# A change to a kernel

A Trainium2 kernel in raw Bass. Each change is traced through the code before it is run; then its result is given, and at the end why.

## The inputs

From the reference program:

~~~python
kernel_name = 'mk_conv_attn_hybrid_d4_conv_nhwc96_r4_de6c17'
~~~

The reference program's inputs, by name, type and shape:

~~~text
x: float32 [32, 56, 56, 24]
L0_conv_ln1_g: float32 [24]
L0_conv_ln1_b: float32 [24]
L0_conv_wq: float32 [24, 24]
L0_conv_wk: float32 [24, 24]
L0_conv_wv: float32 [24, 24]
L0_conv_wo: float32 [24, 24]
L0_conv_bo: float32 [24]
L0_conv_w1: float32 [24, 96]
L0_conv_b1: float32 [96]
L0_conv_w2: float32 [96, 24]
L0_conv_b2: float32 [24]
L0_conv_ln2_g: float32 [24]
L0_conv_ln2_b: float32 [24]
L1_conv_ln_w: float32 [24]
L1_conv_ln_b: float32 [24]
L1_conv_w_in: float32 [24, 96]
L1_conv_b_in: float32 [96]
L1_conv_conv_w: float32 [3, 3, 48, 24]
L1_conv_conv_b: float32 [24]
L2_attn_w1: float32 [48, 24]
L2_attn_bn1_gamma: float32 [48]
L2_attn_bn1_beta: float32 [48]
L2_attn_bn1_mean: float32 [48]
L2_attn_bn1_var: float32 [48]
L2_attn_r: float32 [48, 48]
L2_attn_i: float32 [48, 48]
L2_attn_rb: float32 [48]
L2_attn_ib: float32 [48]
L2_attn_w2: float32 [24, 48]
L2_attn_bn2_gamma: float32 [24]
L2_attn_bn2_beta: float32 [24]
L2_attn_bn2_mean: float32 [24]
L2_attn_bn2_var: float32 [24]
L2_ffn_W1: float32 [96, 24]
L2_ffn_b1: float32 [96]
L2_ffn_W2: float32 [24, 96]
L2_ffn_b2: float32 [24]
L3_attn_w1: float32 [48, 24]
L3_attn_bn1_gamma: float32 [48]
L3_attn_bn1_beta: float32 [48]
L3_attn_bn1_mean: float32 [48]
L3_attn_bn1_var: float32 [48]
L3_attn_r: float32 [48, 48]
L3_attn_i: float32 [48, 48]
L3_attn_rb: float32 [48]
L3_attn_ib: float32 [48]
L3_attn_w2: float32 [24, 48]
L3_attn_bn2_gamma: float32 [24]
L3_attn_bn2_beta: float32 [24]
L3_attn_bn2_mean: float32 [24]
L3_attn_bn2_var: float32 [24]
L3_ffn_W1: float32 [96, 24]
L3_ffn_b1: float32 [96]
L3_ffn_W2: float32 [24, 96]
L3_ffn_b2: float32 [24]
~~~

## The kernel

This version passes the check below. Parts that the changes do not touch are left out, as marked.

~~~python
import numpy as np
from contextlib import ExitStack
import concourse.bass as bass
from concourse import mybir
from concourse.alu_op_type import AluOpType as ALU
F32 = mybir.dt.float32
F16 = mybir.dt.float16
F8 = mybir.dt.float8e5
ACT = mybir.ActivationFunctionType
AX = mybir.AxisListType
B, HW, C = 32, 56, 24
NTOK = HW * HW
QI = 4
NQ = B // QI
RW = 32
WS, SHIFT, NH, DH = 7, 3, 3, 8
L = WS * WS
NW = HW // WS
TW = NW * L
HID = 96
HC = HID // RW
CI = 48
TR = 8
TT = TR * HW
NT = HW // TR
EPS = 1e-5
BIG = 1e30
AHEAD = 6
PAIR = 2 * CI
VW = DH + 1
PADL = 64
STEPS = NW * NW // 2
SIDE = PADL + L
HEADS_OF = [(0, 1), (2, 0), (1, 2)]
PADW = HW + 2
KEEP = [("center", 128), ("variance", 128), ("hmask", 3), ("wo", 128),
        ("bo", 1), ("b2", 1), ("cb", 1), ("f3", 2 * HW)]
NBN = 2 * (QI * CI + 2 * RW + 1)
RAW = [("d1", 128), ("d2", 128), ("wq", 128), ("wk", 128), ("wv", 3 * QI * 2 * VW), ("w1", HC * 128),
       ("win", CI), ("d3", RW), ("conv", 9 * RW), ("m28", QI * CI), ("block", QI),
       ("gamma", NBN), ("beta", NBN), ("mean", NBN), ("var", NBN),
       ("mix1_0", QI * CI), ("mix1_1", QI * CI), ("mix2_0", 2 * RW), ("mix2_1", 2 * RW),
       ("ffn1_0", HC * 128), ("ffn1_1", HC * 128), ("ffn2_0", HC * 128), ("ffn2_1", HC * 128),
       ("fb", 2 * (HC + 1)), ("w2", HC * 128),
       ("f1", 2 * HW), ("R0", PAIR), ("R1", PAIR), ("E0", 8 * PAIR), ("E1", 8 * PAIR)]
def offsets(table):
    at, out = 0, {}
    for name, n in table:
        out[name] = (at, n)
        at += n
    return out, at
KEEP_AT, KEEP_N = offsets(KEEP)
RAW_AT, RAW_N = offsets(RAW)
RAW_LOADED = RAW_AT["w2"][0]
LN_WIN1, LN_WIN2, LN_CONV, LN_FIRST = 0, 1, 2, 7
def LN_MIX(l):
    return 3 + 2 * l
def LN_FFN(l):
    return 4 + 2 * l
GROUPS, GROUP_ROWS = 2, HW // 2
CHUNKS = 4
CR = GROUP_ROWS // CHUNKS
CW = CR * HW
LAST_OF = [3, NT - 1]
MIX_OF = [(0, 3), (3, NT)]
FFN_SLOTS = NT + 3
def _tile_order():
    order = [(LN_WIN2, i) for i in range(NW)] + [(LN_CONV, 0), (LN_CONV, 1)]
    order += [(LN_CONV, i) for i in range(2, NT)] + [(LN_MIX(0), i) for i in range(NT)]
    for l in range(2):
        for s in range(FFN_SLOTS):
            if s < NT:
                order.append((LN_FFN(l), s))
            if l == 0 and 0 <= s - 2 < NT:
                order.append((LN_MIX(1), s - 2))
            if l == 1 and s < NW:
                order.append((LN_WIN1, s))
    return order
LN_ORDER = _tile_order()
LN_N = len(LN_ORDER)
LN_AT = {t: k for k, t in enumerate(LN_ORDER)}
LN_AT.update({(LN_FIRST, i): i - NW for i in range(NW)})
def ln_count(q, k):
    return q * LN_N + NW + k + 1
def ln_width(which):
    return TW if which in (LN_FIRST, LN_WIN1, LN_WIN2) else TT
def two_before(k):
    return k >= 2 or -NW + 2 <= k < 0
def center_bank(k):
    which, i = LN_ORDER[k] if k >= 0 else (LN_FIRST, k + NW)
    if which in (LN_FIRST, LN_WIN2):
        return 4 + i % 4
    if which == LN_CONV:
        return 4 + i % 2
    if which == LN_MIX(0):
        return i % 2
    return {LN_MIX(1): 1, LN_WIN1: 1}.get(which, 0)
def variance_bank(k):
    which, i = LN_ORDER[k] if k >= 0 else (LN_FIRST, k + NW)
    if which in (LN_FIRST, LN_WIN2, LN_MIX(0)):
        return 2 + i % 2
    if which == LN_CONV:
        return 6 + i % 2
    return {LN_MIX(1): 3, LN_WIN1: 3}.get(which, 2)
def user_before(bank, k):
    same = [j for j in range(0 if k >= 0 else -NW, k) if bank(j) == bank(k)]
    return same[-1] if same else None
MLP_ORDER = [NW - 1] + list(range(NW - 1))
def rows_needed(i):
    return min((TR * i + TR - 1 - SHIFT) // WS, NW - 2) + 2
ST_H, ST_F1, ST_F2 = 0, 1, 2
ST_STEPS = [HW // 4, 2 * CI // 4, 2 * HW // 4, PAIR // 8, HW // 8, PAIR // 8, HW // 8, NT]
ST_FFN = 7
MIX_STEPS = sum(ST_STEPS[:ST_FFN])
LAYER_STEPS = sum(ST_STEPS)
def ST_I1(a):
    return 3 + 2 * a
def ST_I2(a):
    return 4 + 2 * a
def step_of(l, stage, j=0):
    return l * LAYER_STEPS + sum(ST_STEPS[:stage]) + j
def bank_of(n):
    return n % LAYER_STEPS % 8
def on_scalar(n):
    n %= LAYER_STEPS
    return n < MIX_STEPS and n % 2 == 0
def scalar_fills(n):
    return sum(on_scalar(i) for i in range(n))
def vector_fills(n):
    return n - scalar_fills(n)
FILLS = 2 * LAYER_STEPS
SC_FILLS, VE_FILLS = scalar_fills(FILLS), vector_fills(FILLS)
CHUNK = 6
def build_kernel(nc, x, keep, raw, g2, g4, out, nq=NQ):
    ctx = ExitStack()
    with ctx:
        def sb(name, shape, dt=F32):
            return ctx.enter_context(nc.sbuf_tensor(name, shape, dt))
        def sem(name):
            return ctx.enter_context(nc.semaphore(name))
        keep_sb = sb("keep_sb", [128, KEEP_N])
        g2_sb = sb("g2_sb", [121, HW, 3 * HW])
        turns = sb("turns", [121, 2, 2 * HW])
        terms = sb("terms", [121, 2, 2, CI])
        piece = sb("piece", [121, 2, CHUNK, 2 * HW])
        f1_all = nc.dram_tensor("f1_all", (2, 121, CI * 2 * HW), F32, kind="Internal").ap()
        spike = sb("spike", [128, 1])
        g4_sb = sb("g4_sb", [120, HW, HW])
        xw = sb("xw", [128, NTOK])
        xs = sb("xs", [128, NTOK])
        act_bias = sb("act_bias", [128, 2])
        sq = sb("sq", [128, 2, TT])
        lv = sb("lv", [128, 2, TT])
        rs = sb("rs", [128, 2, TT])
        wq = sb("wq", [128, 128])
        wk = sb("wk", [128, 128])
        wv = sb("wv", [128, 2, 2 * C])
        ident = sb("ident", [128, 128])
        spread = sb("spread", [128, 128])
        w1 = sb("w1", [128, HID])
        w2 = sb("w2", [HID, RW])
        wconv = sb("wconv", [128, 9, RW])
        mix1 = sb("mix1", [128, 2, QI * CI])
        mix2 = sb("mix2", [PAIR, 2, 2 * RW])
        ffn1 = sb("ffn1", [128, 2, HC, 128], F8)
        ffn2 = sb("ffn2", [128, 2, HC, 128], F8)
        fb8 = sb("fb8", [128, 2 * (HC + 1)], F8)
        fb = sb("fb", [128, 2 * (HC + 1)])
        bn_bias = sb("bn_bias", [128, 2])
        area_hz = sb("area_hz", [128, 2 * 64 * PAIR])
        area_ty = sb("area_ty", [128, HW * PAIR + NTOK + HW * 64])
        area_h, area_z = area_hz[:, 0:64 * PAIR], area_hz[:, 64 * PAIR:]
        area_t, area_y = area_ty[:, 0:HW * PAIR], area_ty[:, HW * PAIR:HW * PAIR + NTOK]
        xh = area_ty[:, HW * PAIR + NTOK:]
        ps = ctx.enter_context(nc.psum_tensor("ps", [128, 8, 512], F32))
        def K(name):
            at, n = KEEP_AT[name]
            return keep_sb[:, at:at + n]
        def R(name):
            at, n = RAW_AT[name]
            return area_h[:, at:at + n]
        xhc = xh[:, :].rearrange("p (w h) -> p w h", h=64)
        def part(area, at, *shape):
            n = int(np.prod(shape))
            v = area[:, at:at + n]
            if len(shape) == 2:
                v = v.rearrange("p (a b) -> p a b", b=shape[1])
            if len(shape) == 3:
                v = v.rearrange("p (a b c) -> p a b c", b=shape[1], c=shape[2])
            return v, at + n
        at = 0
        km, at = part(area_h, at, 2, NW, NH * L)
        qk, at = part(area_h, NTOK, 5, NW, PADL)
        qs, ks = qk[:, 0:2], qk[:, 2:5]
        mx, at = part(area_h, at, 2, 2 * NW * NH)
        mxt, at = part(area_h, at, 2, SIDE)
        assert at <= 64 * PAIR
        qm, at = part(area_t, 0, 3, NW, NH * L)
        pt, at = part(area_t, at, 2, 2, 6 * L)
        assert at <= HW * PAIR
        osb, at = part(area_y, 0, 2, TW)
        osn, at = part(area_y, at, 2, TW)
        lns, at = part(area_y, at, TW)
        rec, at = part(area_y, at, TW)
        assert at <= NTOK
        ring = area_z.rearrange("p (b u n) -> p b u n", b=2, n=NH * PADL)
        def value_blocks(b, jj):
            base = ring[64 * jj:64 * jj + L, b, :, 32 * jj:32 * jj + 1]
            return bass.AP(base.tensor, base.offset,
                           [*base.ap[0:1], [NH * PADL, 2 * NW], [PADL + DH, NH], [1, DH]])
        hid, _ = part(area_y, 0, 4, 2, TW)
        pad = area_t[:, 0:PADW * PADW].rearrange("p (h w) -> p h w", w=PADW)
        yc = area_y.rearrange("p (g j n) -> p g j n", g=GROUPS, j=QI)
        h1 = area_h[:, 0:CI * 120].rearrange("p (s w) -> p s w", w=120)
        f1s = area_z[:, 0:CI * 2 * HW].rearrange("p (s n) -> p s n", n=2 * HW)
        zz = [area.rearrange("p (s k) -> p s k", k=64) for area in (area_h, area_z)]
        vv = area_t[:, :].rearrange("p (n s) -> p n s", s=PAIR)
        tt = area_ty[:, 0:2 * HW * PAIR].rearrange("p (r k s) -> p r k s", r=2, s=PAIR)
        m29, _ = part(area_t, 0, QI * CI)
        yy = [area_y[:, :], area_h[:, 0:NTOK]]
        xq8 = area_t[:, 0:NTOK // 4].bitcast(F8)
        at = NTOK // 4
        a16 = area_t[:, at:at + HC * TT].bitcast(F16).rearrange("p (b m n) -> p b m n", b=2, m=HC)
        at += HC * TT
        r16 = area_t[:, at:at + HC * TT // 2].bitcast(F16).rearrange("p (m n) -> p m n", m=HC)
        at += HC * TT // 2
        hq8 = area_t[:, at:at + HC * TT // 2].bitcast(F8).rearrange("p (b m n) -> p b m n", b=2, m=HC)
        at += HC * TT // 2
        o16 = area_t[:, at:at + TT].bitcast(F16).rearrange("p (b n) -> p b n", b=2)
        at += TT
        p16 = area_t[:, at:at + TT // 2].bitcast(F16)
        assert at + TT // 2 <= HW * PAIR
        loaded, tables_loaded = sem("weights_loaded"), sem("transform_tables_loaded")
        x_loaded, w2_loaded = sem("x_loaded"), sem("down_weights_loaded")
        stored = sem("quad_stored")
        su_pe, su_ve, su_sc = sem("setup_product"), sem("setup_vector"), sem("setup_root")
        centered, squared, var_made, logged, root, normed = (
            sem("centered"), sem("squared"), sem("variance_made"), sem("variance_logged"),
            sem("inverse_deviation"), sem("tile_normed"))
        q_made, k_made, v_made = sem("q_made"), sem("k_made"), sem("v_made")
        q_kept, k_kept, v_kept = sem("q_kept"), sem("k_kept"), sem("v_kept")
        q_masked, k_masked = sem("q_masked_by_head"), sem("k_masked_by_head")
        scored, maxed = sem("scores_made"), sem("row_max")
        max_turned, max_kept, max_rows = sem("max_turned"), sem("turned_max_kept"), sem("max_rows_written")
        cross, exped, weighed = sem("turned_scores_made"), sem("probs_ready"), sem("values_weighed")
        out_kept, sum_spread, sum_logged, sum_inverted = (
            sem("pair_out_kept"), sem("sums_spread"), sem("sum_logged"), sem("sum_inverted"))
        out_normed, projected, attended = sem("out_normed"), sem("projected"), sem("attention_added")
        ring_ready, pads_ready = sem("value_ring_zeroed"), sem("mixer_pads_zeroed")
        up_made, geglu, down_made, mlp_added, reordered = (
            sem("mlp_up"), sem("gelu_done"), sem("mlp_down"), sem("mlp_added"), sem("tile_reordered"))
        border, conved, neg_exped, log1ped, sigmoided, silued, conv_moved, conv_added = (
            sem("border_zeroed"), sem("conv_made"), sem("conv_negative_exp"), sem("conv_log"),
            sem("conv_sigmoid"), sem("silu_done"), sem("silu_at_its_image"), sem("conv_added"))
        terms_loaded, table_made, table_stored = (
            sem("terms_loaded"), sem("table_product"), sem("table_stored"))
        table_loaded, m29_loaded = sem("table_loaded"), sem("spike_rows_loaded")
        extra, filled, sc_kept, ve_kept = (
            sem("input_pads_set"), sem("mixer_filled"), sem("mixer_kept_by_scalar"),
            sem("mixer_kept_by_vector"))
        f_up, f_half, f_relu, f_hid, f_down, f_out, f_bias, ffn_added = (
            sem("ffn_up"), sem("ffn_up_half"), sem("ffn_relu"), sem("ffn_hidden"), sem("ffn_down"),
            sem("ffn_down_half"), sem("ffn_biased"), sem("ffn_added"))
        passed_pe, passed_ve, passed_gp = sem("pe_passed"), sem("vector_passed"), sem("gpsimd_passed")
        N_WIN, N_SETUP_VE = 33, 34
        block = ctx.enter_context(nc.Block())
        @block.sync
        def _(sp):
            sp.dma_start(keep_sb[:, :], keep).then_inc(loaded, 16)
            sp.dma_start(area_h[:, 0:RAW_LOADED], raw[:, 0:RAW_LOADED]).then_inc(loaded, 16)
            sp.sem_inc(stored, 1)
            def load(q):
                sp.dma_start(xw[:, :], x[bass.ds(q, 1), :, :].rearrange("a p n -> (a p) n")
                             ).then_inc(x_loaded, 16)
            def store(q):
                sp.wait_ge(ffn_added, q * 2 * NT + 2 * NT)
                for j in range(QI):
                    sp.dma_start(out[bass.ds(q, 1), C * j:C * j + C, :].rearrange("a p n -> (a p) n"),
                                 xs[RW * j:RW * j + C, :]).then_inc(stored, 16)
            load(0)
            at = RAW_AT["m28"][0]
            sp.dma_start(m29[1:128, :], raw[0:127, at:at + QI * CI]).then_inc(m29_loaded, 16)
            sp.dma_start(m29[0:1, :], raw[127:128, at:at + QI * CI]).then_inc(m29_loaded, 16)
            for to, n, frm in ((0, HW, 0), (HW + 1, 64 - HW - 1, HW + 1), (64, HW, 0)):
                for u in range(2):
                    a, b = HW * u + frm, HW * u + frm + n
                    at = RAW_AT["f1"][0]
                    sp.dma_start(turns[to:to + n, u, :], raw[a:b, at:at + 2 * HW]).then_inc(terms_loaded, 16)
                    for l in range(2):
                        at = RAW_AT[f"R{l}"][0]
                        sp.dma_start(terms[to:to + n, l, u, :], raw[a:b, at:at + CI]).then_inc(terms_loaded, 16)
            for to in (HW, 64 + HW):
                for u in range(2):
                    sp.dma_start(turns[to:to + 1, u, :], g2[HW + u:HW + u + 1, 0, :]).then_inc(terms_loaded, 16)
                    for l in range(2):
                        at = RAW_AT[f"E{l}"][0] + PAIR * u
                        sp.dma_start(terms[to:to + 1, l, u, :], raw[0:1, at:at + CI]).then_inc(terms_loaded, 16)
            at = RAW_AT["w2"][0]
# ... lines 299 to 307 left out
            def load_table(q, l):
                sp.dma_start(f1s[0:121, :, :], f1_all[l].rearrange("p (s n) -> p s n", n=2 * HW)
                             ).then_inc(table_loaded, 16)
            def write_max_rows(q):
                for t in range(NW):
                    sp.wait_ge(max_kept, q * NW + t + 1)
                    sp.wait_ge(q_masked, q * NW + t + 1)
                    for j in range(QI):
                        g, jj = j // 2, j % 2
                        sp.dma_start(
                            qm[RW * j + 28:RW * j + 29, t % 3, :, :].rearrange("p w (h n) -> p (w h) n", n=L),
                            mxt[NW * NH * g:NW * NH * g + NW * NH, t % 2, PADL * jj:PADL * jj + L]
                        ).then_inc(max_rows, 16)
            def tables(q, between):
                sp.wait_ge(attended, q * NW + NW)
                sp.wait_ge(table_stored, 2 * CI // CHUNK * 16)
                load_table(q, 0)
                sp.wait_ge(reordered, q * NW + NW)
                between()
                sp.wait_ge(filled, q * FILLS + step_of(0, ST_I2(1)))
                load_table(q, 1)
# ... lines 329 to 338 left out
            def zero_ring():
                gp.memset(qk[:, :, :, L:PADL], 0.0)
                gp.memset(area_z, 0.0).then_inc(pads_ready, 1)
            def ones_in_ring():
                gp.sem_inc(passed_gp, 1)
                for jj in range(2):
                    r = slice(64 * jj, 64 * jj + L)
                    for h, c in ((0, 24), (1, 25), (2, 26), (0, 27)):
                        o = PADL * h + RW * jj + c
                        ins = gp.memset(ring[r, :, :, o:o + 1], 1.0)
                ins.then_inc(ring_ready, 1)
# ... lines 350 to 379 left out
            def input_pads():
                gp.memset(xhc[:, 1:HW, HW:64], 0.0)
                gp.memset(xhc[:, 0, HW + 1:64], 0.0)
                gp.tensor_copy(xhc[:, 0, HW:HW + 1], spike[:, :]).then_inc(extra, 1)
            def middle_pads(q, l):
                gp.wait_ge(filled, q * FILLS + step_of(l, ST_F2))
                gp.sem_inc(passed_gp, 1)
                for z in zz:
                    ins = gp.memset(z[:, :, HW:64], 0.0)
                ins.then_inc(pads_ready, 1)
# ... lines 390 to 447 left out
        def _(act):
            act.wait_ge(su_ve, 1)
            act.activation(R("var"), R("var"), ACT.Sqrt).then_inc(su_sc, 1)
            def square(q, which, i):
                k = LN_AT[which, i]
                w = ln_width(which)
                act.wait_ge(centered, ln_count(q, k))
                if two_before(k):
                    act.wait_ge(var_made, ln_count(q, k - 2))
                act.activation(sq[:, k % 2, 0:w], ps[:, center_bank(k), 0:w], ACT.Square
                               ).then_inc(squared, 1)
            def invert(q, which, i):
                k = LN_AT[which, i]
                w = ln_width(which)
                act.wait_ge(var_made, ln_count(q, k))
                act.activation(lv[:, k % 2, 0:w], ps[:, variance_bank(k), 0:w], ACT.Ln
                               ).then_inc(logged, 1)
                if two_before(k):
                    act.wait_ge(normed, ln_count(q, k - 2))
                act.wait_ge(logged, ln_count(q, k))
                act.activation(rs[:, k % 2, 0:w], lv[:, k % 2, 0:w], ACT.Exp, scale=-0.5
                               ).then_inc(root, 1)
            def norm(q, which):
                for i in range(NW + 1):
                    if i < NW:
                        square(q, which, i)
                    if i >= 1:
                        invert(q, which, i - 1)
# ... lines 476 to 518 left out
            def mlp(q):
                for u in range(2 * NW):
                    act.wait_ge(up_made, q * 2 * NW + u + 1)
                    if u >= 4:
                        act.wait_ge(down_made, q * NW + u // 2 - 1)
                    b = 2 * (u % 3)
                    act.activation(hid[0:HID, u % 4, :, :], ps[0:HID, b:b + 2, 0:TW], ACT.Gelu
                                   ).then_inc(geglu, 1)
            def conv(q):
                act.preload_act_table_set("natural_log_exp_and_others")
                square(q, LN_CONV, 0)
                for i in range(NT):
                    if i + 1 < NT:
                        square(q, LN_CONV, i + 1)
                    invert(q, LN_CONV, i)
                for g in range(GROUPS):
                    k = (q * GROUPS + g) * 2
# ... lines 536 to 554 left out
            def mixer(q, l):
                for st in range(ST_FFN):
                    for j in range(ST_STEPS[st]):
                        n = step_of(l, st, j)
                        if on_scalar(n):
                            act.wait_ge(filled, q * FILLS + n + 1)
                            dst, src = mixer_move(st, j, n)
                            act.activation(dst, src, ACT.Relu if st in (ST_H, ST_F2) else ACT.Copy
                                           ).then_inc(sc_kept, 1)
# ... lines 564 to 603 left out
        def _(ve):
            n_su = [0]
            def su(ins):
                n_su[0] += 1
                ins.then_inc(su_ve, 1)
                ve.wait_ge(su_ve, n_su[0])
# ... lines 610 to 657 left out
            def scale(q, which, i, o, **kw):
                k = LN_AT[which, i]
                w = ln_width(which)
                ve.wait_ge(root, ln_count(q, k))
                a, b = ps[:, center_bank(k), 0:w], rs[:, k % 2, 0:w]
                if len(o.shape) == 3:
                    a, b = (v.rearrange("p (h w) -> p h w", w=o.shape[2]) for v in (a, b))
                if kw:
                    ve.sem_inc(passed_ve, 1)
                ve.tensor_tensor(o, a, b, ALU.mult, **kw).then_inc(normed, 1)
            def scale_conv(q, i):
                scale(q, LN_CONV, i, pad[:, 1 + TR * i:1 + TR * i + TR, 1:1 + HW])
            def scale_windows(q, which, i):
                scale(q, which, i, xh[:, TW * i:TW * i + TW])
            def scale_mix(q, l, i):
                scale(q, LN_MIX(l), i,
                      xhc[:, :, TR * i:TR * i + TR].rearrange("p w h -> p h w"))
# ... lines 675 to 731 left out
            def mlp(q):
                for i in range(NW):
                    ve.wait_ge(down_made, q * NW + i + 1)
                    row = MLP_ORDER[i]
                    sl = slice(TW * row, TW * row + TW)
                    ve.scalar_tensor_tensor(xw[:, sl], ps[:, 6 + i % 2, 0:TW], K("b2"), xw[:, sl],
                                            ALU.add, ALU.add).then_inc(mlp_added, 1)
# ... lines 739 to 756 left out
            def mixer(q, l):
                for st in range(ST_FFN):
                    for j in range(ST_STEPS[st]):
                        n = step_of(l, st, j)
                        if not on_scalar(n):
                            ve.wait_ge(filled, q * FILLS + n + 1)
                            dst, src = mixer_move(st, j, n)
                            if st in (ST_H, ST_F2):
                                ins = ve.tensor_scalar(dst, src, 0.0, None, ALU.max)
                            else:
                                ins = ve.tensor_copy(dst, src)
                            ins.then_inc(ve_kept, 1)
# ... lines 769 to 791 left out
                        sl = slice(TT * (s - 2), TT * (s - 1))
                        ve.tensor_tensor(xs[:, sl], xs[:, sl], p16, ALU.add).then_inc(ffn_added, 1)
                    if 0 <= s - 1 < NT:
                        b, k = (s - 1) % 2, l * NT + s - 1
                        for m in range(HC):
                            ve.wait_ge(f_half, (q * 2 * NT + k) * HC + m + 1)
                            if m == 0 and k >= 1:
                                ve.wait_ge(f_hid, q * 2 * NT + k)
                            ve.tensor_scalar(r16[:, m, :], a16[:, b, m, :], fb[:, o + m:o + m + 1],
                                             0.0, ALU.add, ALU.max).then_inc(f_relu, 1)
                        ve.wait_ge(f_relu, (q * 2 * NT + k + 1) * HC)
                        if k >= 2:
                            ve.wait_ge(f_down, q * 2 * NT + k - 1)
                        ve.sem_inc(passed_ve, 1)
                        ve.tensor_copy(hq8[:, b, :, :], r16, saturate=False).then_inc(f_hid, 1)
            for i in range(NW):
                scale_windows(0, LN_FIRST, i)
            with ve.Fori(0, nq) as q:
                window_attention(q)
                for i in range(NW):
                    scale(q, LN_WIN2, i, xh[:, TW * i:TW * i + TW])
                mlp(q)
                conv(q)
                for l in range(2):
                    mixer(q, l)
                    ffn(q, l)
        @block.tensor
        def _(pe):
            def mm(o, a, b, start=True, stop=True):
                return pe.matmul(o, a, b, start=start, stop=stop)
            pe.wait_ge(loaded, 32)
            mm(ps[:, 0, 0:128], R("d1"), R("wq")).then_inc(su_pe, 1)
            mm(ps[:, 1, 0:128], R("d1"), R("wk")).then_inc(su_pe, 1)
            mm(ps[:, 2, 0:3 * QI * 2 * VW], R("d1"), R("wv")).then_inc(su_pe, 1)
            mm(ps[:, 3, 0:HC * 128], R("d2"), R("w1")).then_inc(su_pe, 1)
            mm(ps[0:CI, 4, 0:RW], R("win")[0:RW, :], R("d3")[0:RW, :]).then_inc(su_pe, 1)
            pe.wait_ge(su_ve, N_WIN)
            mm(ps[:, 5, 0:9 * RW], R("d1")[0:CI, :], R("conv")[0:CI, :]).then_inc(su_pe, 1)
            pe.wait_ge(su_ve, N_SETUP_VE)
            pe.wait_ge(pads_ready, 3)
            def center(q, which, i, src):
                k = LN_AT[which, i]
                w = ln_width(which)
                before = user_before(center_bank, k)
                if before is not None:
                    pe.wait_ge(normed, ln_count(q, before))
                mm(ps[:, center_bank(k), 0:w], K("center"), src[:, w * i:w * i + w]
                   ).then_inc(centered, 1)
            def variance(q, which, i):
                k = LN_AT[which, i]
                w = ln_width(which)
                before = user_before(variance_bank, k)
                pe.wait_ge(squared, ln_count(q, k))
                if before is not None:
                    pe.wait_ge(logged, ln_count(q, before))
                mm(ps[:, variance_bank(k), 0:w], K("variance"), sq[:, k % 2, 0:w]
                   ).then_inc(var_made, 1)
            def norm(q, which):
                for i in range(-2, NW):
                    if i + 2 < NW:
                        center(q, which, i + 2, xw)
                    if i >= 0:
                        variance(q, which, i)
            def window_attention(q):
                def quadrants(bank, still, moving, w, dst):
                    for j in range(QI):
                        g, jj = j // 2, j % 2
                        r = slice(RW * j, RW * j + RW)
                        ins = mm(ps[PADL * jj:PADL * jj + PADL, bank + g, dst:dst + NH * L],
                                 still[r, w, :], moving[r, w, :])
                    return ins
                pe.wait_ge(normed, q * LN_N + NW)
                pe.wait_ge(ring_ready, q + 1)
                for n in range(-8, STEPS + 4):
                    t, dw = n // 4, n % 4
                    k = n + AHEAD
                    if 0 <= k < STEPS:
                        u = k // 4
                        if k % 4 == 0:
                            pe.wait_ge(q_kept, q * NW + u + 1)
                            pe.wait_ge(k_masked, q * NW + u + 1)
                        if k >= 1:
                            pe.wait_ge(maxed, q * STEPS + k)
                        pe.sem_inc(passed_pe, 1)
                        for i in range(2):
                            ins = quadrants(0, qs[:, u % 2], km[:, u % 2], 2 * (k % 4) + i, NH * L * i)
                        ins.then_inc(scored, 1)
                    if 0 <= n < STEPS:
                        if dw == 0:
                            pe.wait_ge(max_rows, q * NW * 64 + 64 * t + 64)
                        if n >= 1:
                            pe.wait_ge(exped, q * STEPS + n)
                        pe.sem_inc(passed_pe, 1)
                        for i in range(2):
                            ins = quadrants(2, ks[:, t % 3], qm[:, t % 3], 2 * dw + i, NH * L * i)
                        ins.then_inc(cross, 1)
                    k = n - 1
                    if 0 <= k < STEPS:
                        u = k // 4
                        pe.wait_ge(exped, q * STEPS + k + 1)
                        if k % 4 == 0:
                            pe.wait_ge(v_kept, q * NW + u + 1)
                            if u >= 1:
                                pe.wait_ge(out_kept, q * NW + u)
                        for i in range(2):
                            w = 2 * (k % 4) + i
                            for h in range(NH):
                                for g in range(2):
                                    o = NH * L * i + L * h
                                    ins = mm(ps[PADL * g:PADL * g + PADL, 4, L * w:L * w + L],
                                             ring[0:SIDE, u % 2, 2 * w + g, PADL * h:PADL * h + PADL],
                                             pt[0:SIDE, k % 2, g, o:o + L], start=h == 0, stop=h == NH - 1)
                        ins.then_inc(weighed, 1)
                    if dw == 0 and t + 2 < NW:
                        u = t + 2
                        xt = xh[:, TW * u:TW * u + TW]
                        if u >= 2:
                            pe.wait_ge(v_kept, q * NW + u - 1)
                            pe.wait_ge(max_kept, q * NW + u - 1)
                        mm(ps[:, 7, 0:TW], wk[:, :], xt).then_inc(k_made, 1)
                        mm(ps[:, 6, 0:TW], wq[:, :], xt).then_inc(q_made, 1)
                    if dw == 1 and 0 <= t - 1 < NW:
                        pe.wait_ge(out_kept, q * NW + t)
                        if t - 1 >= 1:
                            pe.wait_ge(attended, q * NW + t - 1)
                        mm(ps[:, 5, 0:TW], spread[:, :], osb[:, (t - 1) % 2, :]).then_inc(sum_spread, 1)
                    if dw == 1 and 0 <= t + 1 < NW:
                        u = t + 1
                        pe.wait_ge(k_kept, q * NW + min(u + 2, NW))
                        for w in range(NW):
                            for jj in range(2):
                                ins = mm(ps[PADL * jj:PADL * jj + L, 7, 2 * C * w:2 * C * w + 2 * C],
                                         xh[:, TW * u + L * w:TW * u + L * w + L], wv[:, jj, :])
                        ins.then_inc(v_made, 1)
                        pe.wait_ge(q_kept, q * NW + min(u + 2, NW))
                        pe.wait_ge(maxed, q * STEPS + 4 * u + 4)
                        mm(ps[0:2 * NW * NH, 6, 0:SIDE], mx[0:SIDE, u % 2, :], ident[0:SIDE, 0:SIDE]
                           ).then_inc(max_turned, 1)
                    if dw == 3 and 0 <= t - 1 < NW:
                        pe.wait_ge(out_normed, q * NW + t)
                        mm(ps[:, 5, 0:TW], K("wo"), osn[:, (t - 1) % 2, :]).then_inc(projected, 1)
            def mlp(q):
                pe.wait_ge(normed, ln_count(q, LN_AT[LN_WIN2, NW - 1]))
                pe.wait_ge(w2_loaded, 16 * HC)
                for i in range(NW + 1):
                    if i < NW:
                        row = MLP_ORDER[i]
                        for p in range(2):
                            u = 2 * i + p
                            if u >= 3:
                                pe.wait_ge(geglu, q * 2 * NW + u - 2)
                            pe.sem_inc(passed_pe, 1)
                            for jj in range(2):
                                r = slice(64 * p + RW * jj, 64 * p + RW * jj + RW)
                                ins = mm(ps[0:HID, 2 * (u % 3) + jj, 0:TW], w1[r, :],
                                         xh[r, TW * row:TW * row + TW])
                            ins.then_inc(up_made, 1)
                    if i >= 1:
                        i1 = i - 1
                        if i1 >= 2:
                            pe.wait_ge(mlp_added, q * NW + i1 - 1)
                        pe.wait_ge(geglu, q * 2 * NW + 2 * i1 + 2)
                        pe.sem_inc(passed_pe, 1)
                        for j in range(QI):
                            ins = mm(ps[RW * j:RW * j + RW, 6 + i1 % 2, 0:TW], w2[:, :],
                                     hid[0:HID, (2 * i1 + j // 2) % 4, j % 2, :])
                        ins.then_inc(down_made, 1)
            def conv(q):
                def center_conv(i):
                    pe.wait_ge(reordered, q * NW + rows_needed(i))
                    center(q, LN_CONV, i, xs)
                def tap(g, n):
                    dy, dx = n // 3, n % 3
                    pe.sem_inc(passed_pe, 1)
                    for c in range(CHUNKS):
                        h = GROUP_ROWS * g + CR * c + dy
                        for j in range(QI):
                            r = slice(RW * j, RW * j + RW)
                            ins = mm(ps[RW * c:RW * c + RW, 4 * g + j, 0:CW].rearrange("p (h w) -> p h w", w=HW),
                                     wconv[r, n, :], pad[r, h:h + CR, dx:dx + HW], start=n == 0, stop=n == 8)
                    return ins
                def move(g):
                    pe.wait_ge(silued, (q * GROUPS + g + 1) * 2)
                    pe.sem_inc(passed_pe, 1)
                    for c in range(CHUNKS):
                        r = slice(RW * c, RW * c + RW)
                        for j in range(QI):
                            ins = mm(ps[RW * j:RW * j + RW, 4 * g + c, 0:CW], ident[r, r], yc[r, g, j, :])
                        ins.then_inc(conv_moved, 1)
                def center_mix(i):
                    pe.wait_ge(conv_added, q * GROUPS * CHUNKS + (TR * i + TR - 1) // CR + 1)
                    center(q, LN_MIX(0), i, xs)
                def variance_mix(i):
                    pe.wait_ge(conv_added, q * GROUPS * CHUNKS + CHUNKS)
                    variance(q, LN_MIX(0), i)
                center_conv(0)
                center_conv(1)
                pe.wait_ge(mlp_added, q * NW + NW)
                for i in range(LAST_OF[0] + 1):
                    variance(q, LN_CONV, i)
                    center_conv(i + 2)
                pe.wait_ge(border, q + 1)
                pe.wait_ge(normed, ln_count(q, LN_AT[LN_CONV, LAST_OF[0]]))
                tap(0, 0)
                tap(0, 1)
                variance(q, LN_CONV, 4)
                center_conv(6)
                tap(0, 2)
                variance(q, LN_CONV, 5)
                tap(0, 3)
                tap(0, 4)
                variance(q, LN_CONV, 6)
                for n in range(5, 9):
                    ins = tap(0, n)
                ins.then_inc(conved, 1)
                pe.wait_ge(normed, ln_count(q, LN_AT[LN_CONV, LAST_OF[1]]))
                for n in range(6):
                    tap(1, n)
                move(0)
                tap(1, 6)
                tap(1, 7)
                center_mix(0)
                center_mix(1)
                variance_mix(0)
                tap(1, 8).then_inc(conved, 1)
                center_mix(2)
                variance_mix(1)
                variance_mix(2)
                move(1)
                center_mix(3)
                center_mix(4)
                for i in range(3, NT):
                    variance_mix(i)
                    if i + 2 < NT:
                        center_mix(i + 2)
            def mixer(q, l):
                def bank_free(n):
                    if n % LAYER_STEPS >= 8:
                        if on_scalar(n - 8):
                            pe.wait_ge(sc_kept, q * SC_FILLS + scalar_fills(n - 7))
                        else:
                            pe.wait_ge(ve_kept, q * VE_FILLS + vector_fills(n - 7))
                def all_kept(n):
                    if scalar_fills(n):
                        pe.wait_ge(sc_kept, q * SC_FILLS + scalar_fills(n))
                    pe.wait_ge(ve_kept, q * VE_FILLS + vector_fills(n))
                f3 = K("f3").rearrange("p (r n) -> p r n", r=2)
                pe.wait_ge(normed, ln_count(q, LN_AT[LN_MIX(l), NT - 1]))
                pe.wait_ge(extra, q * 2 + l + 1)
                for j in range(ST_STEPS[ST_H]):
                    n = step_of(l, ST_H, j)
                    bank_free(n)
                    pe.sem_inc(passed_pe, 1)
                    for i in range(4):
                        w = 4 * j + i
                        for g in range(2):
                            r = slice(64 * g, 64 * g + 64)
                            ins = mm(ps[r, bank_of(n), PAIR * i:PAIR * i + PAIR],
                                     xhc[r, w, :], mix1[r, l, PAIR * g:PAIR * g + PAIR])
                    ins.then_inc(filled, 1)
                all_kept(step_of(l, ST_F1))
                pe.wait_ge(table_loaded, q * 32 + l * 16 + 16)
                for j in range(0, ST_STEPS[ST_F1], 2):
                    n = step_of(l, ST_F1, j)
                    bank_free(n)
                    bank_free(n + 1)
                    pe.sem_inc(passed_pe, 1)
                    for i in range(4):
                        c, o = 2 * j + i, 2 * HW * i
                        for g in range(2):
                            r = slice(64 * g, 64 * g + HW + 1)
                            ins = mm(ps[0:120, bank_of(n + g), o:o + 2 * HW], h1[r, c, :], f1s[r, c, :])
                            if i == 3:
                                ins.then_inc(filled, 1)
                all_kept(step_of(l, ST_F2))
                pe.wait_ge(tables_loaded, 16 * 7)
                for j in range(0, ST_STEPS[ST_F2], 2):
                    n = step_of(l, ST_F2, j)
                    bank_free(n)
                    bank_free(n + 1)
                    pe.sem_inc(passed_pe, 1)
                    for i in range(4):
                        k1 = 2 * j + i
                        for r in range(2):
                            for a in range(2):
                                rows = slice(64 * a, 64 * a + HW)
                                ins = mm(ps[0:112, bank_of(n + a), PAIR * i:PAIR * i + PAIR],
                                         g2_sb[rows, k1, HW - HW * r:3 * HW - HW * r],
                                         tt[rows, r, k1, :], start=r == 0, stop=r == 1)
                                if i == 3 and r == 1:
                                    ins.then_inc(filled, 1)
                for a in range(2):
                    if a == 0:
                        all_kept(step_of(l, ST_I1(0)))
                        pe.wait_ge(pads_ready, 3 + 3 * q + l + 1)
                    for j in range(ST_STEPS[ST_I1(a)]):
                        n = step_of(l, ST_I1(a), j)
                        bank_free(n)
                        for i in range(8):
                            s, o = 8 * j + i, HW * i
                            mm(ps[0:64, bank_of(n), o:o + HW], zz[a][0:112, s, :], f3[0:112, 0, :])
                            ins = mm(ps[64:120, bank_of(n), o:o + HW], zz[a][0:112, s, 0:HW],
                                     f3[0:112, 1, :])
                        ins.then_inc(filled, 1)
                    all_kept(step_of(l, ST_I2(a)))
                    for j in range(ST_STEPS[ST_I2(a)]):
                        n = step_of(l, ST_I2(a), j)
                        bank_free(n)
                        for i in range(8):
                            n2 = 8 * j + i
                            ins = mm(ps[0:PAIR, bank_of(n), HW * i:HW * i + HW],
                                     vv[0:120, n2, :], g4_sb[:, n2, :])
                        ins.then_inc(filled, 1)
                all_kept(step_of(l, ST_FFN))
            def ffn(q, l):
                for s in range(FFN_SLOTS):
                    if s < NT:
                        if s >= 3:
                            pe.wait_ge(f_out, q * 2 * NT + l * NT + s - 2)
                        elif s >= 1:
                            pe.wait_ge(ve_kept, q * VE_FILLS + vector_fills(step_of(l, ST_FFN, s)))
                        for g in range(2):
                            for a in range(2):
                                o = 64 * g + RW * a
                                ins = mm(ps[o:o + RW, 7, 0:TT], mix2[:, l, RW * g:RW * g + RW],
                                         yy[a][0:PAIR, TT * s:TT * s + TT])
                        ins.then_inc(filled, 1)
                    if 0 <= s - 1 < NT:
                        variance(q, LN_FFN(l), s - 1)
                    if l == 0 and 0 <= s - 3 < NT:
                        variance(q, LN_MIX(1), s - 3)
                    if l == 1 and 0 <= s - 1 < NW:
                        variance(q, LN_WIN1, s - 1)
                    if 0 <= s - 2 < NT:
                        i = s - 2
                        k = q * 2 * NT + l * NT + i
                        if s < NT:
                            pe.wait_ge(ve_kept, q * VE_FILLS + vector_fills(step_of(l, ST_FFN, s) + 1))
                        else:
                            pe.wait_ge(f_out, k)
                        pe.wait_ge(f_hid, k + 1)
                        pe.sem_inc(passed_pe, 1)
                        for m in range(HC):
                            ins = mm(ps[:, 7, 0:TT], ffn2[:, l, m, :], hq8[:, i % 2, m, :],
                                     start=m == 0, stop=m == HC - 1)
                        ins.then_inc(f_down, 1)
                    if 0 <= s - 1 < NT:
                        i = s - 1
                        k = q * 2 * NT + l * NT + i
                        pe.wait_ge(normed, ln_count(q, LN_AT[LN_FFN(l), i]))
                        for m in range(HC):
                            if i >= 1:
                                pe.wait_ge(f_half, (k - 1) * HC + m + 1)
                            pe.sem_inc(passed_pe, 1)
                            mm(ps[:, 4 + m, 0:TT], ffn1[:, l, m, :], xq8[:, TT * i:TT * i + TT]
                               ).then_inc(f_up, 1)
                    if s < NT:
                        pe.wait_ge(ve_kept, q * VE_FILLS + vector_fills(step_of(l, ST_FFN, s) + 1))
                        center(q, LN_FFN(l), s, xs)
                    if l == 0 and 0 <= s - 2 < NT:
                        pe.wait_ge(ffn_added, q * 2 * NT + s - 1)
                        center(q, LN_MIX(1), s - 2, xs)
                    if l == 1 and s < NW:
                        if s == 0:
                            pe.wait_ge(x_loaded, q * 16 + 32)
                        center(q, LN_WIN1, s, xw)
            pe.wait_ge(x_loaded, 16)
            norm(0, LN_FIRST)
            with pe.Fori(0, nq) as q:
                window_attention(q)
                pe.wait_ge(attended, q * NW + NW)
                norm(q, LN_WIN2)
                mlp(q)
                conv(q)
                for l in range(2):
                    mixer(q, l)
                    ffn(q, l)
                pe.wait_ge(ffn_added, q * 2 * NT + 2 * NT)
def _pack(table, parts):
    at, n = offsets(table)
    a = np.zeros((128, n), np.float32)
    for name, (o, w) in at.items():
        p = parts[name]
        a[:p.shape[0], o:o + w] = p.reshape(p.shape[0], w)
    return a
def _blocks(a, rows, cols, cw):
    o = np.zeros((QI, RW, a.shape[1], QI, cw), np.float32)
    for j in range(QI):
        o[j, :rows, :, j, :cols] = a[:rows, :, :cols]
    return o.reshape(QI * RW, a.shape[1], QI * cw)
def _column(v, n=QI):
    o = np.zeros((n, RW), np.float32)
    o[:, :C] = v
    return o.reshape(-1, 1)
def _gain(g, b):
    o = np.zeros((RW, RW), np.float32)
    o[range(RW), range(RW)] = 1
    o[range(C), range(C)] = g
    o[:C, 28] = b
    return o
def _constants():
    c = {}
    m = np.eye(RW)
    m[:C, :C] -= 1.0 / C
    c["center"] = np.kron(np.eye(QI), m)
    m = np.zeros((RW, RW))
    m[:C, :C] = 1.0 / C
    m[28, :C] = EPS
    m[28, C:] = 1.0
    c["variance"] = np.kron(np.eye(QI), m)
    c["istack"] = np.tile(np.eye(L), (2, 1))
    c["ident"] = np.eye(2 * L)
    p = np.arange(128)
    c["qmask"] = (p[:, None] // RW % 2 == np.arange(2)).astype(float)
    c["hmask"] = ((p[:, None] % RW // DH == np.arange(NH)) | (p[:, None] % RW >= C)).astype(float)
    half = (p[:2 * L, None] // L == np.arange(2)).astype(float)
    c["half"] = half
# ... lines 1209 to 1228 left out
def kernel(**inputs):
# ... lines 1230 to 1272 left out
    for n, fill in (("gamma", 0), ("beta", 0), ("mean", 0), ("var", 1)):
        v = np.full((128, NBN), fill, np.float32)
        for l in range(2):
            bn = "L%d_attn_bn%%d_%s" % (l + 2, n)
            v[:, l * QI * CI:(l + 1) * QI * CI] = np.tile(a[bn % 1], QI)
# ... lines 1278 to 1283 left out
    for l in range(2):
# ... lines 1285 to 1293 left out
        p[f"R{l}"] = np.tile(np.repeat(np.stack([rd, idg]), HW, axis=0), (1, 2))
# ... lines 1295 to 1299 left out
        fb[:, l, :HC] = np.tile(a[t + "b1"].reshape(HC, RW).T, (QI, 1))
# ... lines 1301 to 1304 left out
    args = [nc.dram_tensor(n, v.shape, F32, kind="ExternalInput").ap() for n, v in arrays.items()]
    args.append(nc.dram_tensor("y_out", (NQ, QI * C, NTOK), F32, kind="ExternalOutput").ap())
# ... lines 1307 to 1311 left out
~~~

## The check

Each version is built for the chip and then run in the instruction-level simulator with its race detector on. The run must end, and the outputs must be finite and agree with the reference within bounds. A version can fail by a data race, a semaphore race, a deadlock, NaN or inf, wrong values, a read of memory that it has not written, or a refusal by the build. The simulator fills memory that was never written with NaN and refuses most reads of bytes that still belong to an earlier tile.

## Change 1, to the kernel above

~~~diff
--- before.py
+++ after.py
@@ -91,7 +91,7 @@
     if which in (LN_FIRST, LN_WIN2):
         return 4 + i % 4
     if which == LN_CONV:
-        return 4 + i % 2
+        return 4 + i % 3
     if which == LN_MIX(0):
         return i % 2
     return {LN_MIX(1): 1, LN_WIN1: 1}.get(which, 0)
@@ -100,7 +100,7 @@
     if which in (LN_FIRST, LN_WIN2, LN_MIX(0)):
         return 2 + i % 2
     if which == LN_CONV:
-        return 6 + i % 2
+        return 7
     return {LN_MIX(1): 3, LN_WIN1: 3}.get(which, 2)
 def user_before(bank, k):
     same = [j for j in range(0 if k >= 0 else -NW, k) if bank(j) == bank(k)]
@@ -984,24 +984,23 @@
                 def variance_mix(i):
                     pe.wait_ge(conv_added, q * GROUPS * CHUNKS + CHUNKS)
                     variance(q, LN_MIX(0), i)
-                center_conv(0)
-                center_conv(1)
+                for i in range(3):
+                    center_conv(i)
                 pe.wait_ge(mlp_added, q * NW + NW)
-                for i in range(LAST_OF[0] + 1):
-                    variance(q, LN_CONV, i)
-                    center_conv(i + 2)
+                variance(q, LN_CONV, 0)
+                for i in range(3, 6):
+                    variance(q, LN_CONV, i - 2)
+                    center_conv(i)
+                variance(q, LN_CONV, 4)
                 pe.wait_ge(border, q + 1)
                 pe.wait_ge(normed, ln_count(q, LN_AT[LN_CONV, LAST_OF[0]]))
                 tap(0, 0)
+                center_conv(6)
                 tap(0, 1)
-                variance(q, LN_CONV, 4)
-                center_conv(6)
+                variance(q, LN_CONV, 5)
                 tap(0, 2)
-                variance(q, LN_CONV, 5)
-                tap(0, 3)
-                tap(0, 4)
                 variance(q, LN_CONV, 6)
-                for n in range(5, 9):
+                for n in range(3, 9):
                     ins = tap(0, n)
                 ins.then_inc(conved, 1)
                 pe.wait_ge(normed, ln_count(q, LN_AT[LN_CONV, LAST_OF[1]]))
@@ -1009,8 +1008,8 @@
                     tap(1, n)
                 move(0)
                 tap(1, 6)
+                center_mix(0)
                 tap(1, 7)
-                center_mix(0)
                 center_mix(1)
                 variance_mix(0)
                 tap(1, 8).then_inc(conved, 1)
~~~

### Trace

1. Hunks in order.
- `center_bank`, LN_CONV: `4 + i % 2` becomes `4 + i % 3`. The seven tiles take banks 4,5,6,4,5,6,4.
- `variance_bank`, LN_CONV: `6 + i % 2` becomes 7 for every tile.
- Tensor `conv`, head: `center_conv(0..2)` now stands before the `mlp_added` wait. Then come variance 0; variance 1, center 3; variance 2, center 4; variance 3, center 5; variance 4. Center 6 goes after tap(0,0), variance 5 after tap(0,1), variance 6 after tap(0,2), and taps 3 to 8 follow.
- Tail: `center_mix(0)` moves ahead of `tap(1, 7)`.

2. Counts. `ln_count` goes by LN_ORDER, and conv centers are still issued 0..6 and variances 0..6. `centered`, `var_made`, `squared` and `logged` therefore keep their numbering. ScalarE and VectorE address banks through the same two functions, so `square`, `invert` and `scale` follow the new banks.

3. Does the single variance bank hang the chain? ScalarE runs sq0, sq1, inv0, sq2, inv1, sq3, inv2, sq4, inv3 and so on.
- Variance 0: `user_before` finds no earlier bank 7 user with k >= 0, so only `squared` is awaited.
- Variance 1 waits for squared 1 and logged 0. inv0 follows sq1 and needs only var 0, so this is met.
- Center 3 (bank 4) waits for normed 0, which needs inv0. Met.
- Variance 2 waits for squared 2 and logged 1; inv1 needs var 1, already issued.
- Center 4 (bank 5) waits for normed 1. Met.
- Variance 3 waits for squared 3, which needs centered 3 (issued), and for logged 2, which needs var 2 (issued).
- Center 5 (bank 6) waits for normed 2. Met.
- Variance 4 waits for squared 4 and logged 3: sq4 comes after inv2, and inv3 needs var 3. Met.

The VectorE order of `scale_conv` sits in its `conv`, which is left out; ascending `normed` counts are what the printed waits assume. No cycle appears.

4. The last tiles. `normed` for tile 3 is awaited before tap(0,0), and var 3 is already issued. Center 6 (bank 4) waits for normed 3 and for reordered 8. Variance 5 waits for squared 5 and logged 4: sq5 needs centered 5, which is issued, and inv4 needs var 4, also issued. Variance 6 waits for squared 6 and logged 5: sq6 comes after inv4, and inv5 needs var 5. Taps of group 0 write banks 0 to 3, apart from banks 4 to 7. Taps of group 1 start after `normed` of tile 6, which lies behind the last read of banks 4, 5, 6 and 7. This stretch holds.

5. `sq[:, k % 2]` and `rs[:, k % 2]`: `square` waits `var_made` for k - 2, and `invert` waits `normed` for k - 2. Neither depends on the bank formulas, so the buffers stay guarded.

6. The earlier `center_mix(0)`. It waits conv_added >= 7 // 7 + 1 = 2 past the base, and the increments follow move(0), which precedes it on the queue. It writes bank 0, the bank that move(0) filled with chunk 0; a count of 2 covers chunk 0's add and chunk 1's, if the adds go in chunk order (VectorE `conv` is left out). tap(1,7) writes banks 4 to 7 and does not meet bank 0. ScalarE needs `conved` for group 1 only after tap(1,8), and conv_added 2 belongs to group 0, so there is no cycle from printed lines.

7. Now the head: who used banks 4, 5 and 6 last when centers 0, 1 and 2 are issued? `mlp` has just run.
- The up product for u writes banks 2*(u%3) and the next. u = 14 takes 4 and 5, u = 15 takes 0 and 1. The last down product (i1 = 7) waits `geglu` to 16, so every Gelu read of banks 4 and 5 is finished. Centers 0 and 1 are safe against `mlp`.
- The down product writes `ps[RW * j:RW * j + RW, 6 + i1 % 2, 0:TW]`. i1 = 6 goes to bank 6 and i1 = 7 to bank 7. VectorE reads them with `ve.scalar_tensor_tensor(xw[:, sl], ps[:, 6 + i % 2, 0:TW], ...)` and increments `mlp_added`.

8. Question: what orders center 2, now in bank 6, after VectorE's read of bank 6 for i = 6, which is the increment that takes `mlp_added` to q*8 + 7?
- The wait before down product i1 = 7 is `mlp_added >= q * NW + i1 - 1` = q*8 + 6. It covers reads i = 0..5 and leaves i = 6 open.
- `center_conv(2)` waits `reordered >= q*8 + rows_needed(2)`. rows_needed(2) = min((16 + 7 - 3) // 7, 6) + 2 = 2 + 2 = 4. Four reordered tiles rest on adds 0..3.
- `center` itself waits `normed` for the previous user of bank 6 in LN_ORDER. That is LN_WIN2 tile 6, done before `mlp` began; `user_before` knows nothing of the `mlp` products.
- `pe.wait_ge(mlp_added, q * NW + NW)` comes after center 2 in the new text. Before the change center 2 was in bank 4 and stood behind that wait, and only banks 4 and 5 were written ahead of it.

So no printed wait covers the seventh add.

9. Could the left-out rest of the `mlp` side close it? Only if the fourth `reordered` increment came after the seventh add. The staggered `rows_needed` counts, and the separate wait for all eight adds, point to reordering tile by tile beside the adds. The lines themselves are unseen.

10. Consequence. TensorE writes all 128 partitions of bank 6, columns 0:448 (TT = 448), with `start=True`. VectorE reads columns 0:392 of the same bank. The Trainium skill's PSUM page says that a TensorE write and a VectorE read on one bank and quadrant at once are a `PSUM_COLLISION`, and that accesses must be guarded by bank. If the write lands first, row MLP_ORDER[6] = 5 of the residual takes centred values. TensorE's in-order matmuls give no order against VectorE.

11. Bank 7 next: variance 0 comes after the wait for `mlp_added` at 8, so both down banks are read by then. That spot is guarded; the gap is bank 6 alone.

12. Weighing. No cycle, illegal operand or unwritten read was found. The fault is an unordered write of bank 6 by `center_conv(2)` against the read for MLP tile 6, present in every iteration and visible to a race detector whatever the timing. Wrong values would be only a possible later effect. Forecast: a data race, the remaining doubt being the left-out reorder code.

Verdict before the run: it fails with a data race (chance of passing: 5 in 100).

### Result

The version failed with a data race.

~~~text
PsumBankConflict: PSUM bank conflict (core 0): PE WRITE(ps) and the earlier DVE READ(ps) both use PSUM bank 6, partitions 0-31, and nothing orders them: the earlier instruction is DVE instruction #137 and engine PE is only synchronized with DVE instructions through #136.
Prior Instruction I-2668 : DVE TensorScalarPtr wait:S[mlp_down]>=R[DVE_tmp_2534] out=[dt.float32@xw_set+1960:[[3136, 128], [1, 392]]] in=[dt.float32@ps_set+3072:[[4096, 128], [1, 392]], dt.float32@keep_sb_set+388:[[502, 128], [1, 1]], dt.float32@xw_set+1960:[[3136, 128], [1, 392]]] op0=AluOpType.add reverse0=False op1=AluOpType.add reverse1=False apply_transpose=False is_tensor_scalar_addr=False is_scalar_tensor_tensor=True is_tensor_tensor_scan=False negate_second_output=False  update:S[mlp_added]++1
Current Instruction I-5449 :  PE Matmult wait:S[tile_normed]>=R[PE_tmp_5280] out=[dt.float32@ps_set+3072:[[4096, 128], [1, 448]]] in=[dt.float32@xs_set+896:[[3136, 128], [1, 448]], dt.float32@keep_sb_set:[[502, 128], [1, 128]]] start_tensor_calc=True stop_tensor_calc=True tile_size=(128, 128) tile_position=(0, 0)  update:S[centered]++1
~~~

## Trying a fix

Step 8 found it. PE's ps+3072 is bank 6, and its xs+896 is 2 * 448, hence center_conv(2). DVE #137 touches xw+1960, 5 * 392, hence the add of MLP tile 6. The repair must supply mlp_added at q * NW + 7 before that center.

~~~diff
--- before.py
+++ after.py
@@ -985,6 +985,8 @@
                     pe.wait_ge(conv_added, q * GROUPS * CHUNKS + CHUNKS)
                     variance(q, LN_MIX(0), i)
-                for i in range(3):
-                    center_conv(i)
+                center_conv(0)
+                center_conv(1)
+                pe.wait_ge(mlp_added, q * NW + NW - 1)
+                center_conv(2)
                 pe.wait_ge(mlp_added, q * NW + NW)
                 variance(q, LN_CONV, 0)
~~~

The seventh mlp_added increment belongs to the bank 6 read, so the write now follows it. VectorE's printed adds await only down_made, already issued, so no cycle arises. The eighth increment comes later on VectorE, which makes the uncounted one safe. Center 2 still precedes the full wait that guards bank 7. Steps 3 to 6 show no second fault in the bank rotation or the earlier center_mix(0); left-out VectorE and ScalarE lines remain the main doubt. Chance of passing: 92 in 100.

The patched version passed the check.

The pass confirms that the wait for seven adds closes the reported conflict; the patched version was not run on a chip. It cures the fault: the bank 6 read now ends before center 2 writes. It adds no more order than that read needs, and keeps the three banks, the single variance bank and center 2 ahead of the full wait. The one overlap that it takes back, of center 2 with that read, is the fault itself.

## Why change 1 failed

The deciding rule is in the PSUM page of the Trainium skill and in the message: two engines on one bank and quadrant must be ordered. Before the change, center 2 stood in bank 4 behind the wait for all eight adds. By that page a chip would be harmed by an overlap, through a `PSUM_COLLISION` and wrong read data, and a write landing first would spoil the residual. Neither the failing nor the patched version was run on a chip.

The trace in hindsight. The forecast was right, and step 8 decided it; its three counts hold. Step 9 rested on the left-out reorder code; the result settles that doubt, since nothing there ordered the seventh add before center 2. Step 6 assumed chunk order in the left-out VectorE `conv`, and step 3 ascending `scale_conv`. The patched version keeps the single variance bank and the earlier `center_mix(0)`, and it passed, so the checker accepts them together; neither was tested alone.

To carry over. When a PSUM bank rotation is changed, or a write to a bank is moved ahead of a wait, find the last accesses to that bank by the other engines in the preceding phase too, and check that some chain of waits orders them before the first write. A helper such as `user_before`, which lists only its own kind of tile, does not supply that wait.
